# A change to a kernel

A Trainium2 kernel in Tile for eight cores. Each change is traced through the code before it is run; then its result is given, and at the end why.

## The inputs

From the reference program:

~~~python
kernel_name = 'mk_macaron_d1_jaxref_r4_3b79d4'
~~~

The reference program's inputs, by name, type and shape, before any split over the cores:

~~~text
L0_attn_x: bfloat16 [4, 1024, 256]
L0_attn_ln_g: bfloat16 [256]
L0_attn_ln_b: bfloat16 [256]
L0_attn_w_qkvb: bfloat16 [256, 1024]
L0_attn_b_qkvb: bfloat16 [1024]
L0_attn_w_out: bfloat16 [256, 256]
L0_attn_b_out: bfloat16 [256]
L0_ffn_w1_w: bfloat16 [1024, 256]
L0_ffn_w1_s: bfloat16 [1024]
L0_ffn_w2_w: bfloat16 [1024, 256]
L0_ffn_w2_s: bfloat16 [1024]
L0_ffn_h1_w: bfloat16 [1024, 1024]
L0_ffn_h1_s: bfloat16 [1024]
L0_ffn_h2_w: bfloat16 [1024, 1024]
L0_ffn_h2_s: bfloat16 [1024]
L0_ffn_w3_w: bfloat16 [256, 1024]
L0_ffn_w3_s: bfloat16 [256]
~~~

## The kernel

This version passes the check below. Parts that the changes do not touch are left out, as marked.

~~~python
import numpy as np
import concourse.bass as bass
import concourse.tile as tile
from concourse import mybir
from concourse.libnrt import (
    PhysicalAddress,
    get_dma_mask_from_physical,
    logical_to_physical_core_id,
)
from concourse.kernels.custom_comms.operand import DstId, remote_transfer
A = mybir.AluOpType
AF = mybir.ActivationFunctionType
F32 = mybir.dt.float32
BF = mybir.dt.bfloat16
POOL = mybir.EngineType.Pool
AX = mybir.AxisListType.X
T, HID, DH = 1024, 256, 1024
C = 16
NB = T // C
L = 256
NS = T // L
NT = L // 2
NBS = L // C
CH = 128
LN_EPS = 1e-5
def input_shard_spec():
    every = ("core_a", "core_b", "hbm")
    spec = {"L0_attn_x": (("core_a", "core_b"), None, None), "L0_ffn_w3_w": (None, every)}
    for nm in ("w1", "w2", "h1", "h2"):
        spec[f"L0_ffn_{nm}_w"] = (every, None)
        spec[f"L0_ffn_{nm}_s"] = (every,)
    return spec
def _pick(ps, pd, n, taken, last=False):
    free = get_dma_mask_from_physical(ps, pd) & ~taken
    es = [e for e in range(16) if free >> e & 1]
    es = es[-n:] if last else es[:n]
    assert len(es) == n
    return sum(1 << e for e in es)
HOP = {("DVE", "DVE"): 130, ("DVE", "PE"): 180, ("DVE", "ACT"): 150, ("DVE", "POOL"): 160, ("PE", "PE"): 200,
       ("PE", "ACT"): 200, ("PE", "DVE"): 200, ("ACT", "PE"): 165, ("ACT", "DVE"): 145, ("ACT", "ACT"): 145,
       ("ACT", "POOL"): 150, ("POOL", "DVE"): 75, ("POOL", "PE"): 120, ("POOL", "ACT"): 90, ("POOL", "POOL"): 60}
TICK, WARM, TOLT = 3400.0, 3500, 400
SPLIT = lambda c: True
GLUP = True
TAILW = 1.0
PRI = (10, 20, 30, 40, 50, 60, 70, 12, 32, 42, 51, 58, 72)
TOLP = 100
class Ring:
    def __init__(self, tiles):
        self.tiles, self.queue, self.next = tiles, [], 0
        self.free = [0.0] * len(tiles)
    def new(self, jump=False):
        v = Buf(self)
        v.jump = jump
        if not jump:
            self.queue.append(v)
        return v
class Buf:
    def __init__(self, ring):
        self.ring, self.slot, self.users, self.left, self.end = ring, None, 0, 0, 0.0
    def __call__(self):
        return self.ring.tiles[self.slot]
class Op:
    __slots__ = ("i", "eng", "dur", "fn", "deps", "outs", "need", "lat", "pr", "crit", "bufs", "first", "ready", "start", "end", "loose", "tol", "stg")
class Plan:
    def __init__(self):
        self.ops, self.writers, self.pr, self.crit, self.tol = [], {}, 0, False, TOLP
    def __call__(self, eng, dur, fn, r=(), w=(), lat=0, after=()):
        o = Op()
        o.i, o.eng, o.dur, o.fn, o.lat, o.pr, o.crit = len(self.ops), eng, dur, fn, lat, self.pr, self.crit
        o.deps, o.outs, o.bufs, o.first, o.ready, o.start, o.end = [], [], [], [], 0.0, None, None
        o.loose, o.tol = set(), self.tol
        seen = set()
        for k in tuple(r) + tuple(after):
            for d in (self.writers.get(k, ()) if not isinstance(k, Op) else (k,)):
                if d.i not in seen:
                    seen.add(d.i)
                    o.deps.append(d)
                    d.outs.append(o)
        for k in w:
            if isinstance(k, Buf) and k not in self.writers:
                o.first.append(k)
            if isinstance(k, Buf) and k in self.writers:
                f = self.writers[k][0]
                if f.i not in seen:
                    seen.add(f.i)
                    o.deps.append(f)
                    o.loose.add(f.i)
                    f.outs.append(o)
            self.writers.setdefault(k, []).append(o)
        for k in set(k for k in tuple(r) + tuple(w) if isinstance(k, Buf)):
            o.bufs.append(k)
            k.users += 1
        o.need = len(o.deps)
        o.stg = getattr(self, 'stg', 'init')
        self.ops.append(o)
        return o
    def use(self, b):
        self.ops[-1].bufs.append(b)
        b.users += 1
    def run(self):
        for o in self.ops:
            for b in o.bufs:
                b.left = b.users
        engs = ("PE", "DVE", "ACT", "POOL", "SP")
        free = {e: 0.0 for e in engs}
        cand = {e: [] for e in engs}
        crit = {e: [o for o in self.ops if o.crit and o.eng == e] for e in engs}
        cpos = {e: 0 for e in engs}
        for o in self.ops:
            if o.need == 0:
                cand[o.eng].append(o)
        memo = {}
        tail = {}
        for o in reversed(self.ops):
            tail[o.i] = o.dur + o.lat + max((tail[x.i] + self.link(o, x) for x in o.outs), default=0.0)
        W = TAILW
        for o in self.ops:
            o.pr = -tail[o.i] * W + o.pr * (1 - W) * 1000 if o.pr != -1 else -1e9
        def bound(o):
            if o.i in memo:
                return memo[o.i]
            t = 0.0
            for d in o.deps:
                t = max(t, (d.end if d.end is not None else bound(d) + d.dur + d.lat) + self.link(d, o))
            memo[o.i] = t
            return t
        done, order, n = 0, [], len(self.ops)
        busy = []
        while done < n:
            best = None
            memo.clear()
            for strict in (True, False):
                for e in engs:
                    cl = crit[e]
                    while cpos[e] < len(cl) and cl[cpos[e]].start is not None:
                        cpos[e] += 1
                    co = cl[cpos[e]] if cpos[e] < len(cl) else None
                    cb = max(bound(co), free[e]) if co is not None else None
                    pick = None
                    ok = []
                    for o in cand[e]:
                        t = max(o.ready, free[e])
                        bad = False
                        for b in o.first:
                            q = b.ring
                            if not b.jump and q.queue[q.next] is not b:
                                bad = True
                                break
                            m = min((f for f in q.free if f is not None), default=None)
                            if m is None:
                                bad = True
                                break
                            t = max(t, m)
                        if bad:
                            continue
                        if strict and co is not None and not o.crit and t + o.dur > cb + o.tol and t + 1200 > cb:
                            continue
                        ok.append((t, o))
                    if not ok:
                        continue
                    t0 = min(t for t, _ in ok)
                    t, o = min(((t, o) for t, o in ok if t <= t0 + 1), key=lambda x: (not x[1].crit, x[1].pr, x[1].i))
                    if best is None or t < best[0]:
                        best = (t, o)
                if best is not None:
                    break
            assert best is not None, [(e, [(o.i, o.pr) for o in c][:6]) for e, c in cand.items()]
            t, o = best
            cand[o.eng].remove(o)
            for b in o.first:
                q = b.ring
                k = min((f, i) for i, f in enumerate(q.free) if f is not None)[1]
                b.slot, q.free[k] = k, None
                q.next += not b.jump
            if o.eng == "PE":
                w = self.writers["S0"][0].end
                f = max(free["PE"], w + 200) if w is not None else t
                while t - f > 60:
                    busy = [x for x in busy if x[0] > f - TICK]
                    k = int(min((t - f) / 0.515, 320, WARM - sum(x[1] for x in busy)))
                    if k < 64:
                        if len(busy) == 0 or WARM - sum(x[1] for x in busy) >= 64:
                            break
                        f = busy[0][0] + TICK + 1
                        continue
                    d = Op()
                    d.i, d.eng, d.dur, d.lat, d.pr, d.crit, d.bufs, d.start = -1, "PE", k * 0.515, 0, 99, False, [], f
                    d.ready = f
                    d.fn = lambda k=k: self.dummy(k)
                    d.end = f + d.dur
                    order.append(d)
                    busy.append((d.end, k))
                    f = d.end
                busy.append((t + o.dur, o.dur / 0.515 * 0.9))
            o.start, o.end = t, t + o.dur + o.lat
            free[o.eng] = t + o.dur
            for b in o.bufs:
                b.left -= 1
                b.end = max(b.end, o.end)
                if b.left == 0:
                    b.ring.free[b.slot] = b.end + 180
            order.append(o)
            done += 1
            for x in o.outs:
                x.need -= 1
                x.ready = max(x.ready, o.end + self.link(o, x))
                if x.need == 0:
                    cand[x.eng].append(x)
        self.length = max(o.end for o in order)
        return sorted(order, key=lambda o: (o.start, o.i))
    @staticmethod
    def link(d, o):
        if d.eng == o.eng == "PE" or d.i in o.loose:
            return 0
        return HOP.get((d.eng, o.eng), 150)
def dve(n, mode=1):
    return (66 + n / mode) / 0.96
def act(n, bias=False):
    return (62 + n) / 1.2 + (93 if bias else 0)
def pool(n):
    return 100 + 2 * n
def pe(n, k=1):
    return k * max(25, n * 0.515)
def kernel(tc, ins, outs):
    nc = tc.nc
    V, S_, G, PE, SP = nc.vector, nc.scalar, nc.gpsimd, nc.tensor, nc.sync
    x_d, out_d = ins["L0_attn_x"], outs[0]
    def bc(ap, axis, n):
        u = ap.unsqueeze(axis)
        shape = list(u.shape)
        shape[axis] = n
        return u.to_broadcast(shape)
    r = np.arange(128)
    ident_np = np.eye(128, dtype=np.float32)
    ones_np = (r[:, None] // 16 == r[None, :] // 16).astype(np.float32)
    caus_np = (r[:, None] % 16 <= np.arange(16)[None, :]).astype(np.float32)
    const_np = np.concatenate([ident_np, ones_np, caus_np], axis=1)
    const_d = nc.inline_tensor(np.ascontiguousarray(const_np), "macaron_consts")
    from contextlib import ExitStack
    with ExitStack() as es:
        es.enter_context(nc.allow_low_precision(reason="sums are taken in fp32, only the results are bf16"))
        cst = es.enter_context(tc.tile_pool(name="cst", bufs=1))
        psc = es.enter_context(tc.tile_pool(name="psc", bufs=1, space=bass.MemoryType.PSUM))
        P = Plan()
        def t_(name, shape, dt=BF):
            return cst.tile(shape, dt, name=name)
        rings = {}
        def buf(name, n, shape, dt=BF):
            if name not in rings:
                rings[name] = Ring([t_(f"{name}_{i}", shape, dt) for i in range(n)])
            return rings[name].new()
        bankF = Ring([psc.tile([128, 512], F32, name=f"bankF{i}") for i in range(2)])
        bankP = Ring([psc.tile([128, 512], F32, name=f"bankP{i}") for i in range(2)])
        bankA = Ring([[psc.tile([128, 4, C, 8], F32, name=f"bankA{i}") for i in range(2)]])
        S_bank = psc.tile([128, 512], F32, name="S_bank")
        S_ps, spare = S_bank[:, 0:128], S_bank[:, 128:448]
        P.dummy = lambda k: PE.matmul(spare[:, 0:k], lhsT=zero[:, 0:128], rhs=zero[:, 0:k], start=False, stop=True, skip_group_check=True)
        cps = psc.tile([128, 512], F32, name="cps")
        ut_ps = cps[:, 0:128]
        W12 = t_("W12", [128, 8, 4, 128])
        WH1 = t_("WH1", [128, 8, 8, 128])
        WH2 = t_("WH2", [128, 8, 8, 128])
        W3 = t_("W3", [128, 8, 256])
        zr = [t_(f"zr{q}", [128, 2, 2, NT]) for q in range(NS)]
        orr = [t_(f"orr{q}", [128, 2, NT]) for q in range(NS)]
        gat = [t_(f"gat{q}", [128, 8, HID]) for q in range(NS)]
        def bf_ps(b, shape):
            n = int(np.prod(shape[1:]))
            v = b()[:].bitcast(BF)[:, 0:n]
            return v
        vec = t_("vec", [128, 128])
        vec2 = t_("vec2", [128, 128])
        cf = t_("cf", [128, 272], F32)
        ident, onesb, caus = t_("ident", [128, 128]), t_("onesb", [128, 128]), t_("caus", [128, 16])
        mhalf = t_("mhalf", [128, 1], F32)
        warm = t_("warm", [128, 1], F32)
        zero = t_("zero", [128, 512])
        row0 = t_("row0", [128, 128])
        xin = t_("xin", [128, NS, HID])
        wq_raw = t_("wq_raw", [128, 2, 4, 128])
        wout = t_("wout", [128, 2, HID])
        bout = t_("bout", [128, HID])
        raw = {"w1": t_("raw_w1", [128, 256]), "w2": t_("raw_w2", [128, 256]), "h1": t_("raw_h1", [128, 1024]),
               "h2": t_("raw_h2", [128, 1024]), "w3": t_("raw_w3", [128, 2, 128])}
        Tw = Ring([t_(f"Tw{i}", [128, C, C, 8]) for i in range(4)])
        def dma(eng, out, src, key, after=(), dur=380, lat=2100):
            P(eng, dur, lambda: (SP if eng == "SP" else S_).dma_start(out=out, in_=src), r=after, w=[key], lat=lat)
        V.memset(vec[:], 0.0)
        V.memset(zero[:], 0.0)
        for i in range(NS):
            if i == NS - 1:
                G.memset(gat[i][:], 0.0)
                continue
            gv = gat[i][:].rearrange("p a b -> p (a b)")
            for j in range(0, 2048, 512):
                V.tensor_scalar(gv[:, j:j + 512], zero[:], 1.0, None, A.mult)
        P("DVE", 75, lambda: V.memset(mhalf[:], -0.5), w=["vec0", "zero", "mhalf"])
        P("DVE", 600, lambda: V.memset(S_bank[:], 0.0), w=["S0"])
        P("DVE", 75, lambda: V.memset(vec2[:], 0.0), w=["vec20"])
        P("DVE", 75, lambda: V.memset(row0[:], 1.0), w=["row0"])
        P("ACT", 1400, lambda: S_.activation(warm[:], mhalf[:], AF.Gelu), r=["mhalf"], w=["warm"])
        dma("SP", cf[:], const_d[:, :], "cf")
        for i, nm in enumerate(("w1", "w2", "h1", "h2")):
            dma("ACT", vec[i:i + 1, :], ins[f"L0_ffn_{nm}_s"].rearrange("(r c) -> r c", c=128), "vec", after=["vec0"])
        dma("ACT", vec[4:6, :], ins["L0_ffn_w3_s"].rearrange("(r c) -> r c", c=128), "vec", after=["vec0"])
        for nm in ("w1", "w2", "h1", "h2"):
            dma("SP", raw[nm][:], ins[f"L0_ffn_{nm}_w"][:, :], "raw_" + nm)
        dma("SP", raw["w3"][:], ins["L0_ffn_w3_w"].rearrange("(o p) i -> p o i", p=128), "raw_w3")
        pid = SP.partition_id()
        par = pid % 2
        for q in range(NS):
            dma("SP", xin[:, q, :], x_d[0, bass.ds(par * NT + q * L, NT), :], ("x", q), dur=700)
            if q == 0:
                dma("ACT", vec2[0:2, :], ins["L0_attn_ln_g"].rearrange("(r c) -> r c", c=128), "vec2", after=["vec20"])
                dma("ACT", vec2[2:4, :], ins["L0_attn_ln_b"].rearrange("(r c) -> r c", c=128), "vec2", after=["vec20"])
                dma("SP", vec2[4:8, :], ins["L0_attn_b_qkvb"].rearrange("(s c) -> s c", c=256)[:, bass.ds(par * 128, 128)],
                    "vec2", after=["vec20"], dur=700)
                for kt in range(2):
                    dma("SP", wq_raw[:, kt], ins["L0_attn_w_qkvb"][kt * 128:(kt + 1) * 128, :]
                        .rearrange("p (s c) -> p s c", c=256)[:, :, bass.ds(par * 128, 128)], "wq_raw", dur=700)
        dma("SP", wout[:], ins["L0_attn_w_out"].rearrange("(k p) o -> p k o", p=128), "wout")
        dma("SP", bout[:], ins["L0_attn_b_out"][:].partition_broadcast(128), "bout")
        P("DVE", 135, lambda: V.tensor_copy(ident[:], cf[:, 0:128]), r=["cf"], w=["ident"])
        P.pr = 3
        P("DVE", 135, lambda: V.tensor_copy(onesb[:], cf[:, 128:256]), r=["cf"], w=["onesb"])
        P("DVE", 75, lambda: V.tensor_copy(caus[:], cf[:, 256:272]), r=["cf"], w=["caus"])
        def clear(t, k, dur):
            P("DVE", dur, lambda: V.memset(t[:], 0.0), w=[k])
        for i, t in enumerate(Tw.tiles):
            clear(t, "Tw0", 1075)
        P.pr = 0
        col = t_("col", [128, 8], F32)
        col2 = t_("col2", [128, 8], F32)
        def columns(src, dst, k, bank):
            b = bank.new()
            P("PE", 60, lambda: PE.transpose(bf_ps(b, [128, 128]), src[:], ident[:]), r=[k, "ident"], w=[b])
            P("DVE", 80, lambda: V.tensor_copy(dst[:], bf_ps(b, [128, 8])), r=[b], w=[k + "c"])
        columns(vec, col, "vec", bankF)
        mine = {"12": t_("m12", [128, 4, 128]), "h1": t_("mh1", [128, 8, 128]), "h2": t_("mh2", [128, 8, 128]),
                "3": t_("m3", [128, 2, 128])}
        def prep(nm, src_of, ci, extra, dst, halves, mk, bank):
            dgs = []
            for o, c_ in enumerate(ci):
                d = t_(f"dg_{nm}{o}", [128, 128])
                P("DVE", 165, lambda d=d, c_=c_: V.tensor_scalar(d[:], ident[:], col[:, c_:c_ + 1], float(extra), A.mult, A.mult),
                  r=["vecc", "ident"], w=["dg_" + nm])
                dgs.append(d)
            for lo, hi, eng in halves:
                b = bank.new()
                n = hi - lo
                def mm(b=b, lo=lo, hi=hi):
                    for j in range(lo, hi):
                        src, k = src_of(j)
                        PE.matmul(b()[:, (j - lo) * 128:(j - lo + 1) * 128], lhsT=src, rhs=dgs[k][:], start=True, stop=True)
                P("PE", 60 * n, mm, r=["raw_" + nm, "dg_" + nm], w=[b])
                ev = lambda b=b, lo=lo, hi=hi, n=n, eng=eng: (S_.copy if eng == "ACT" else V.tensor_copy)(
                    dst(lo, hi), b()[:, 0:n * 128])
                P(eng, act(n * 128) if eng == "ACT" else dve(n * 128), ev, r=[b], w=[mk])
        m12, m3 = mine["12"], mine["3"]
        fl = lambda t, lo, hi: t[:, lo:hi].rearrange("p a b -> p (a b)")
        prep("w1", lambda j: (raw["w1"][:, j * 128:(j + 1) * 128], 0), [0], 1.0, lambda a, b: fl(m12, a, b), [(0, 2, "ACT")], "m12", bankF)
        prep("w2", lambda j: (raw["w2"][:, j * 128:(j + 1) * 128], 0), [1], 0.5, lambda a, b: fl(m12, 2 + a, 2 + b), [(0, 2, "DVE")], "m12", bankF)
        P.pr = 1
        prep("h1", lambda j: (raw["h1"][:, j * 128:(j + 1) * 128], 0), [2], 1.0, lambda a, b: fl(mine["h1"], a, b),
             [(0, 4, "ACT"), (4, 8, "DVE")], "mh1", bankP)
        P.pr = 2
        prep("h2", lambda j: (raw["h2"][:, j * 128:(j + 1) * 128], 0), [3], 1.0, lambda a, b: fl(mine["h2"], a, b),
             [(0, 4, "ACT"), (4, 8, "DVE")], "mh2", bankP)
        prep("w3", lambda j: (raw["w3"][:, j, :], j), [4, 5], 0.5, lambda a, b: fl(m3, a, b), [(0, 2, "ACT")], "m3", bankP)
        P.pr = 4
        wq = t_("wq", [128, 2, 4, 128])
        lnb = t_("lnb", [128, 2])
        bias, biash = t_("bias", [128, 4], F32), t_("biash", [128, 1], F32)
        kbias = t_("kbias", [128, 128])
        columns(vec2, col2, "vec2", bankP)
        for kt in range(2):
            P("DVE", 330, lambda kt=kt: V.tensor_scalar(wq[:, kt], wq_raw[:, kt], col2[:, kt:kt + 1], None, A.mult),
              r=["vec2c", "wq_raw"], w=["wq"])
        P("DVE", 70, lambda: V.tensor_copy(lnb[:], col2[:, 2:4]), r=["vec2c"], w=["lnb"])
        bb_ = bankP.new()
        def bmm():
            for sg in range(4):
                for kt in range(2):
                    PE.matmul(bb_()[:, sg:sg + 1], lhsT=wq_raw[:, kt, sg, :], rhs=lnb[:, kt:kt + 1], start=kt == 0, stop=kt == 1)
        P("PE", 400, bmm, r=["lnb", "wq_raw"], w=[bb_])
        P("DVE", 75, lambda: V.tensor_tensor(bias[:], bb_()[:, 0:4], col2[:, 4:8], A.add), r=[bb_, "vec2c"], w=["bias"])
        P("DVE", 165, lambda: V.tensor_scalar(kbias[:], ident[:], bias[:, 1:2], None, A.mult), r=["bias", "ident"], w=["kbias"])
        P("DVE", 70, lambda: V.tensor_scalar(biash[:], bias[:, 3:4], 0.5, None, A.mult), r=["bias"], w=["biash"])
        qT, kT, vT = t_("qT", [128, T]), t_("kT", [128, T]), t_("vT", [128, T])
        Gc = t_("Gc", [128, NB, C])
        x1b = [t_(f"x1b{q}", [128, HID], F32) for q in range(NS)]
        oTs = [t_(f"oTs{q}", [128, 2, NT]) for q in range(NS)]
        u_last = t_("u_last", [128, C])
        ones8 = lambda: onesb[:].rearrange("p (h a) -> p h a", a=C)
        with tc.collective(replica_groups=[list(range(8))],
                           shared_outs=[t[:] for t in [W12, WH1, WH2, W3] + zr + orr + gat], sems=3 * NS + 4) as cc:
            P.pr = 0
            for i, (dst, src, mk, k, lat) in enumerate(((W12, m12, "m12", "W12", 4300), (WH1, mine["h1"], "mh1", "WH1", 7200),
                                                       (WH2, mine["h2"], "mh2", "WH2", 10500), (W3, m3, "m3", "W3", 9500))):
                d_ = dst[:].rearrange("p r a b -> p r (a b)") if k != "W3" else dst[:]
                s_ = src[:].rearrange("p a b -> p (a b)")
                P("POOL", 120, lambda d_=d_, s_=s_, i=i: cc.remote_dma_broadcast_einops(
                    d_, s_, remote_sem=cc.sems[3 * NS + i], repeat="R p f -> S p R f"), r=[mk], w=["send" + k], lat=lat)
            for i, (dst, k) in enumerate(((W12, "W12"), (WH1, "WH1"), (WH2, "WH2"), (W3, "W3"))):
                P("POOL", 60, lambda i=i, dst=dst: cc.wait_inc(cc.sems[3 * NS + i], 16, acquire=[dst[:]]), r=["send" + k], w=[k])
            def pair_send(sem, srcs, dst):
                for arm in tc.SwitchCoreId([POOL], n=128):
                    lg = arm.logical
                    me = lg & 1
                    tr, taken = [], 0
                    for d in (0, 1):
                        pd = logical_to_physical_core_id(lg - me + d, arm.node_id_4, trn_type="TRN2")
                        m = _pick(arm.pa.phys, pd, 8, taken)
                        taken |= m
                        pa = PhysicalAddress.from_phys(pd)
                        tr.append(remote_transfer(dst_ids=[DstId(rid=pa.rid, pnc=pa.pnc)], dma_engine_mask=m,
                                                  remote_sem=sem.sem, src=srcs(d), dst=dst(me)))
                    cc.remote_dma_fused(tr)
            def stats(xt, key):
                st, mv = buf("st", 2, [128, 6], F32), buf("mv", 3, [128, 2], F32)
                P("DVE", 335, lambda: V.bn_stats(st()[:], xt()), r=key, w=[st])
                P("DVE", 80, lambda: V.bn_aggr(mv()[:], st()[:]), r=[st], w=[mv])
                return mv
            def rsq(nm, v, key):
                e, o = buf(nm + "e", 2, [128, 1], F32), buf(nm + "o", 3, [128, 1], F32)
                P("DVE", 70, lambda: V.tensor_scalar(e()[:], v(), LN_EPS, None, A.add), r=key, w=[e])
                P("POOL", 505, lambda: G.tensor_tensor(o()[:], e()[:], mhalf[:, 0:1], A.pow), r=[e, "mhalf"], w=[o])
                return o
            def transp(n, nm):
                b, nT = bankP.new(jump=True), buf(nm, 2, [128, 2, 128])
                def f():
                    for kt in range(2):
                        PE.transpose(bf_ps(b, [128, 256])[:, kt * 128:(kt + 1) * 128], n()[:, kt * 128:(kt + 1) * 128], ident[:])
                P("PE", pe(128, 2), f, r=[n, "ident"], w=[b])
                P("ACT", act(256), lambda: S_.copy(nT()[:].rearrange("p a b -> p (a b)"), bf_ps(b, [128, 256])), r=[b], w=[nT])
                return nT
            def ffn(xt, key, fast):
                mv = stats(xt, key)
                rs = rsq("f", lambda: mv()[:, 1:2], [mv])
                n = buf("n", 2, [128, HID])
                P("DVE", 256, lambda: V.tensor_scalar(n()[:], xt(), mv()[:, 0:1], rs()[:], A.subtract, A.mult),
                  r=list(key) + [mv, rs], w=[n])
                nT = transp(n, "nT")
                h0 = buf("h1T", 2, [128, 8, 128])
                def glu(hf):
                    a, b = bankF.new(), (bankP.new(jump=True) if GLUP else bankF.new())
                    def mm(dst, w0, o):
                        def f():
                            for kt in range(2):
                                PE.matmul(dst()[:, o * 128:(o + 1) * 128], lhsT=W12[:, hf * 4 + o, w0 + kt, :],
                                          rhs=nT()[:, kt, :], start=kt == 0, stop=kt == 1)
                        P("PE", pe(128, 2), f, r=[nT, "W12"], w=[dst])
                    for o in range(4):
                        mm(a, 0, o)
                    for o in range(4):
                        mm(b, 2, o)
                    th, bs_, tm = buf("th", 2, [128, 512], F32), buf("bs", 2, [128, 512]), buf("tm", 2, [128, 512])
                    P("ACT", act(512), lambda: S_.activation(th()[:], a()[:], AF.Tanh, scale=0.5), r=[a], w=[th])
                    P("ACT", act(512), lambda: S_.copy(bs_()[:], b()[:]), r=[b], w=[bs_])
                    for z in range(2):
                        sl = slice(z * 256, z * 256 + 256)
                        P("DVE", dve(256), lambda sl=sl: V.scalar_tensor_tensor(tm()[:, sl], th()[:, sl], 1.0, a()[:, sl], A.add, A.mult),
                          r=[th, a], w=[tm])
                    hv = lambda: h0()[:, hf * 4:hf * 4 + 4, :].rearrange("p a b -> p (a b)")
                    if fast:
                        P("DVE", dve(512, 2), lambda: V.tensor_tensor(hv(), tm()[:], bs_()[:], A.mult), r=[tm, bs_], w=[h0])
                    else:
                        P("POOL", pool(512), lambda: G.tensor_tensor(hv(), tm()[:], bs_()[:], A.mult), r=[tm, bs_], w=[h0])
                glu(0)
                glu(1)
                def layer(nm, wt, h):
                    h2 = buf(nm + "T", 2, [128, 8, 128])
                    def half(hf):
                        a = bankF.new()
                        def mm(o, k0):
                            def f():
                                for kt in range(k0, k0 + 2):
                                    PE.matmul(a()[:, o * 128:(o + 1) * 128], lhsT=wt[:, hf * 4 + o, kt, :],
                                              rhs=h()[:, kt, :], start=kt == 0, stop=kt == 7)
                            P("PE", pe(128, 2), f, r=[h, "W" + nm], w=[a])
                        for o in range(4):
                            for k0 in (0, 2, 4, 6):
                                mm(o, k0)
                        P("ACT", act(512), lambda: S_.activation(h2()[:, hf * 4:hf * 4 + 4, :].rearrange("p a b -> p (a b)"), a()[:], AF.Gelu),
                          r=[a], w=[h2])
                    half(0)
                    half(1)
                    return h2
                h1 = layer("H1", WH1, h0)
                h = layer("H2", WH2, h1)
                y = bankF.new()
                def mm3(k0):
                    def f():
                        for kt in range(k0, k0 + 2):
                            PE.matmul(y()[:, 0:HID], lhsT=h()[:, kt, :], rhs=W3[:, kt, :], start=kt == 0, stop=kt == 7)
                    P("PE", pe(256, 2), f, r=[h, "W3"], w=[y])
                for k0 in range(0, 8, 2):
                    mm3(k0)
                return y
            def stage_f1(q):
                xt = lambda: xin[:, q, :]
                y = ffn(xt, [("x", q)], q == 0)
                x1 = buf("x1", 2, [128, HID], F32)
                P("DVE", dve(256), lambda: V.tensor_tensor(x1()[:], y()[:, 0:HID], xt(), A.add), r=[y, ("x", q)], w=[x1])
                mv = stats(lambda: x1()[:], [x1])
                r1 = rsq("a", lambda: mv()[:, 1:2], [mv])
                v2, rr = buf("v2", 2, [128, 1], F32), buf("rr", 2, [128, 1], F32)
                P("DVE", 70, lambda: V.tensor_scalar(v2()[:], mv()[:, 1:2], r1()[:], r1()[:], A.mult, A.mult), r=[mv, r1], w=[v2])
                r2 = rsq("b", lambda: v2()[:], [v2])
                P("DVE", 70, lambda: V.tensor_tensor(rr()[:], r1()[:], r2()[:], A.mult), r=[r1, r2], w=[rr])
                z = buf("z", 2, [128, HID])
                P("DVE", 330, lambda: V.tensor_scalar(z()[:], x1()[:], mv()[:, 0:1], rr()[:], A.subtract, A.mult), r=[x1, mv, rr], w=[z])
                zT = transp(z, "zT")
                P("POOL", 400, lambda: pair_send(cc.sems[q], lambda d: zT()[:], lambda me: zr[q][:, me]), r=[zT], w=[("zs", q)], lat=2300)
                P("POOL", 60, lambda: cc.wait_inc(cc.sems[q], 16, acquire=[zr[q][:]]), r=[("zs", q)], w=[("zr", q)])
                yy = buf("yy", 2, [128, HID], F32)
                P("POOL", pool(256), lambda: G.tensor_scalar(yy()[:], x1()[:], mv()[:, 0:1], r1()[:], A.subtract, A.mult), r=[x1, mv, r1], w=[yy])
                P("POOL", pool(256), lambda: G.tensor_tensor(yy()[:], yy()[:], x1()[:], A.add), r=[yy, x1], w=[yy])
                P("POOL", pool(256), lambda: G.tensor_tensor(x1b[q][:], yy()[:], bout[:], A.add), r=[yy, "bout"], w=[("x1b", q)])
            def acc_at(j):
                p = j if j >= 8 else 16 - j
                return (p - 8) // 4, (p - 8) % 4, 0 if j >= 8 else p
            kms, kxs, tws, ats = {}, {}, {}, {}
            def stage_p(c):
# ... lines 526 to 530 left out
                at = ats[c] = buf("at", 4, [128, 8, CH])
                kp = bankP.new()
                def mk():
                    PE.matmul(kp()[:, 0:128], lhsT=row0[:], rhs=kbias[:], start=True, stop=False)
                    for kt in range(2):
                        PE.matmul(kp()[:, 0:128], lhsT=zr[q][:, h, kt, :], rhs=wq[:, kt, 1, :], start=False, stop=kt == 1)
                P("PE", pe(128, 3), mk, r=[("zr", q), "wq", "kbias", "row0"], w=[kp])
                ksq, ssq, ss2, rn = buf("ksq", 2, [128, 128], F32), buf("ssq", 2, [128, 8], F32), buf("ss2", 2, [128, 8], F32), buf("rn", 2, [128, 8], F32)
                ktok = buf("ktok", 2, [128, 128])
                P("ACT", act(128, 1), lambda: S_.activation(ksq()[:], kp()[:, 0:128], AF.Square), r=[kp], w=[ksq])
                P("DVE", dve(128), lambda: V.tensor_reduce(ssq()[:], ksq()[:].rearrange("p (h d) -> p h d", d=16), AX, A.add), r=[ksq], w=[ssq])
                P("DVE", 75, lambda: V.tensor_scalar(ss2()[:], ssq()[:], 1e-12, None, A.max), r=[ssq], w=[ss2])
                P("POOL", 1620, lambda: G.tensor_tensor(rn()[:], ss2()[:], mhalf[:].to_broadcast([128, 8]), A.pow), r=[ss2, "mhalf"], w=[rn])
                P("DVE", dve(128), lambda: V.tensor_tensor(ktok()[:].rearrange("p (h d) -> p h d", d=16),
                                                           kp()[:, 0:128].rearrange("p (h d) -> p h d", d=16), bc(rn()[:], 2, 16), A.mult),
                  r=[kp, rn], w=[ktok])
                pj = bankP.new()
                def mp(i, sg):
                    def f():
                        for kt in range(2):
                            PE.matmul(pj()[:, i * 128:(i + 1) * 128], lhsT=wq[:, kt, sg, :], rhs=zr[q][:, h, kt, :], start=kt == 0, stop=kt == 1)
                    P("PE", pe(128, 2), f, r=[("zr", q), "wq"], w=[pj])
                for i, sg in enumerate((3, 2, 0)):
                    mp(i, sg)
                tb, nb = buf("tb", 2, [128, CH], F32), buf("nb", 2, [128, C, 8])
                P("ACT", act(128, 1), lambda: S_.activation(tb()[:], pj()[:, 0:128], AF.Tanh, bias=biash[:], scale=0.5), r=[pj, "biash"], w=[tb])
                P("DVE", 135, lambda: V.tensor_scalar(nb()[:], tb()[:].rearrange("p (b a) -> p a b", a=C), -0.5, -0.5, A.mult, A.add), r=[tb], w=[nb])
                P("ACT", act(128, 1), lambda: S_.activation(vT[:, cs], pj()[:, 128:256], AF.Identity, bias=bias[:, 2:3]), r=[pj, "bias"], w=[("vT", c)])
                P("ACT", act(128, 1), lambda: S_.activation(qT[:, cs], pj()[:, 256:384], AF.Identity, bias=bias[:, 0:1]), r=[pj, "bias"], w=[("qT", c)])
                tp = bankP.new()
                P("PE", pe(128), lambda: PE.transpose(bf_ps(tp, [128, 128]), ktok()[:], ident[:]), r=[ktok], w=[tp])
                kA = buf("kA", 2, [128, C, 8])
                P("DVE", dve(128), lambda: V.tensor_copy(kA()[:], bf_ps(tp, [128, 128]).rearrange("p (b a) -> p a b", a=C)), r=[tp], w=[kA])
# ... lines 564 to 567 left out
                for w in (8, 4, 2, 1):
# ... lines 569 to 581 left out
                    N = g * n * 8
# ... lines 583 to 586 left out
                        P("DVE", dve(64), lambda pv=pv, nn=nn: V.tensor_tensor(
                            Gb()[:].rearrange("p j m b -> p (j m) b")[:, C::2 * C + 2, :], pv(), nn()[:, :, 1, 0], A.mult), r=[ps, nb], w=[Gb])
                    else:
                        for gi in range(g):
                            def f(gi=gi, n=n, w=w, pv=pv, nn=nn):
                                j0 = gi * 2 * w + w
                                V.tensor_tensor(Gb()[:, j0:j0 + w, j0 - w:j0, :],
                                                pv()[:, gi * n:gi * n + n, :].rearrange("p (j m) b -> p j m b", m=w),
                                                bc(nn()[:, gi, 1], 2, w), A.mult)
                            P("DVE", dve(n * 8), f, r=[ps, nb], w=[Gb])
                P("DVE", 135, lambda: V.tensor_copy(tw()[:].rearrange("p j m b -> p (j m) b")[:, ::C + 1, :], nb()[:]), r=[nb, "Tw0"], w=[tw])
# ... lines 598 to 618 left out
                        P("DVE", dve((hi - lo) * (m + 1) * 8, 2), lambda lo=lo, hi=hi: V.tensor_tensor(
                            pv()[:, lo:hi], bc(Gb()[:, m + 1 + lo:m + 1 + hi, m, :], 2, m + 1), bc(tw()[:, m, 0:m + 1, :], 1, hi - lo), A.mult),
                            r=[Gb, tw] + ([rk[m]] if m else []), w=[pr, k_])
# ... lines 622 to 624 left out
                        def mm(j=j, n=n):
                            t, y, x = acc_at(j)
                            ks = [k_ for lo, hi, k_ in pk if lo <= j - m - 1 < hi]
                            P("PE", pe(n * (m + 1) * 8), lambda: PE.matmul(
                                acc()[t][:, y:y + n, x:x + m + 1, :], lhsT=ident[:], rhs=pv()[:, j - m - 1:j - m - 1 + n],
                                start=False, stop=True, skip_group_check=True), r=ks + [acc], w=[ak[i] for i in range(j, j + n)])
                            P.use(pr)
# ... lines 632 to 640 left out
                    P("POOL", pool(512), lambda z=z: G.tensor_tensor(
                        km()[:, z:z + 4], bc(kT[:, cs].rearrange("p (b a) -> p b a", a=C)[:, z:z + 4], 2, 8), bc(ones8(), 1, 4), A.mult),
                        r=[("kT", c), "onesb"], w=[km, ("km", c, z)])
# ... lines 644 to 646 left out
                    P("PE", pe(128), lambda i=i: PE.transpose(bf_ps(xp, [128, 1024])[:, i * 128:(i + 1) * 128], blk(i), ident[:]), r=[km, ("km", c, i // 4 * 4)], w=[xp])
# ... lines 648 to 654 left out
                    def f(i=i, n=n):
                        k_ = kms[c - 1]()[:, 7].rearrange("p h a -> p (h a)") if i == 0 else blk(i - 1)
                        PE.matmul(gps()[:, i * C:(i + 1) * C], lhsT=k_, rhs=kT[:, n * C:(n + 1) * C], start=True, stop=True)
# ... lines 658 to 667 left out
                def dg():
                    d = at()[:].rearrange("p i t -> p (i t)")
                    d = bass.AP(tensor=d.tensor, offset=d.offset, ap=[list(d.ap[0]), [CH + C, 8], [1, C]])
                    G.tensor_tensor(d, d, bc(caus[:], 1, 8), A.mult)
# ... lines 672 to 694 left out
                    P("DVE", dve(8 * hi), lambda lo=lo, hi=hi: V.tensor_tensor(pt()[:, lo:lo + 8, 0:hi], tw()[:, lo:lo + 8, 0:hi, i], bc(w[:, 0:hi], 1, 8), A.mult),
                      r=[wk_, tw] + [("Trow", c, m) for m in range(1, C)], w=[pt, ("pt", n, lo)])
                for lo, hi in ((8, 16), (0, 8)):
                    P("DVE", dve(8 * hi), lambda lo=lo, hi=hi: V.tensor_reduce(u()[:, lo:lo + 8], pt()[:, lo:lo + 8, 0:hi], AX, A.add),
                      r=[pt, ("pt", n, lo)], w=[u])
                ue = buf("ue", 2, [128, 8, C])
                us[n] = buf("us", 18, [128, 128])
                P("DVE", 135, lambda: V.tensor_tensor(ue()[:], bc(u()[:], 1, 8), ones8(), A.mult), r=[u, "onesb"], w=[ue])
# ... lines 703 to 725 left out
                def f():
                    if c > 0:
                        PE.matmul(op()[:, 0:128], lhsT=snc[c]()[:], rhs=qT[:, cs], start=True, stop=True, skip_group_check=True)
                    for i in range(8):
                        PE.matmul(op()[:, i * C:128], lhsT=vs[i]()[:], rhs=at()[:, i, i * C:], start=c == 0 and i == 0,
                                  stop=True, skip_group_check=True)
                P("PE", pe(128) * 6, f, r=vs + [at, ("at", c), ("qT", c)] + ([snc[c]] if c else []), w=[op])
                P("ACT", act(128), lambda: S_.activation(oTs[q][:, c % 2, :], op()[:, 0:128], AF.Copy, scale=-1.0), r=[op], w=[("oT", q)])
            def stage_c(c):
                P.crit = True
                for n in range(c * 8, c * 8 + 8):
                    chain(n)
                P.crit = False
            def stage_x(q):
                P("POOL", 400, lambda: pair_send(cc.sems[NS + q], lambda d: oTs[q][:, d, :], lambda me: orr[q][:, me, :]), r=[("oT", q)], w=[("os", q)], lat=2300)
                P("POOL", 60, lambda: cc.wait_inc(cc.sems[NS + q], 16, acquire=[orr[q][:]]), r=[("os", q)], w=[("or", q)])
            def stage_f2(q):
                ps = bankP.new(jump=True)
                def f():
                    for sg in range(2):
                        PE.matmul(ps()[:, 0:HID], lhsT=orr[q][:, sg, :], rhs=wout[:, sg, :], start=sg == 0, stop=sg == 1)
                P("PE", pe(256, 2), f, r=[("or", q), "wout"], w=[ps])
                x2, xo = buf("x2", 2, [128, HID], F32), buf("xo", 2, [128, HID])
                P("DVE", dve(256), lambda: V.tensor_tensor(x2()[:], ps()[:, 0:HID], x1b[q][:], A.add), r=[ps, ("x1b", q)], w=[x2])
                y = ffn(lambda: x2()[:], [x2], q == NS - 1)
                P("DVE", dve(256), lambda: V.tensor_tensor(xo()[:], y()[:, 0:HID], x2()[:], A.add), r=[y, x2], w=[xo])
                def send():
                    sem = cc.sems[2 * NS + q]
                    for arm in tc.SwitchCoreId([POOL], n=128):
                        lg = arm.logical
                        me = lg % 8
                        pd = logical_to_physical_core_id(lg - me, arm.node_id_4, trn_type="TRN2")
                        pa = PhysicalAddress.from_phys(pd)
                        m = _pick(arm.pa.phys, pd, 8, 0, last=bool(me & 1))
                        cc.remote_dma_fused([remote_transfer(dst_ids=[DstId(rid=pa.rid, pnc=pa.pnc)], dma_engine_mask=m,
                                                             remote_sem=sem.sem, src=xo()[:], dst=gat[q][:, me, :])])
                        if me == 0:
                            cc.wait_inc(sem, 64, acquire=[gat[q][:]])
                P("POOL", 2500, send, r=[xo], w=[("gat", q)])
                for b in range(4):
# ... lines 766 to 787 left out
~~~

## The check

Each version is built for the chip and then run in the instruction-level simulator with its race detector on. The run must end, and the outputs must be finite and agree with the reference within bounds. A version can fail by a data race, a semaphore race, a deadlock, NaN or inf, wrong values, a read of memory that it has not written, or a refusal by the build. The simulator fills memory that was never written with NaN and refuses most reads of bytes that still belong to an earlier tile. Tile gives a tile its slot at its first write; tiles of one tag take their slots in the order in which the code first writes them, while other ready work may be reordered; a deadlock over slots is found when the kernel is built.

## Change 1, to the kernel above

~~~diff
--- before.py
+++ after.py
@@ -102,7 +102,7 @@
         for o in self.ops:
             for b in o.bufs:
                 b.left = b.users
-        engs = ("PE", "DVE", "ACT", "POOL", "SP")
+        engs = ("PE", "DVE", "ACT", "POOL", "SP", "BC")
         free = {e: 0.0 for e in engs}
         cand = {e: [] for e in engs}
         crit = {e: [o for o in self.ops if o.crit and o.eng == e] for e in engs}
@@ -270,6 +270,7 @@
             v = b()[:].bitcast(BF)[:, 0:n]
             return v
         vec = t_("vec", [128, 128])
+        vech = t_("vech", [128, 128])
         vec2 = t_("vec2", [128, 128])
         cf = t_("cf", [128, 272], F32)
         ident, onesb, caus = t_("ident", [128, 128]), t_("onesb", [128, 128]), t_("caus", [128, 16])
@@ -287,38 +288,37 @@
         def dma(eng, out, src, key, after=(), dur=380, lat=2100):
             P(eng, dur, lambda: (SP if eng == "SP" else S_).dma_start(out=out, in_=src), r=after, w=[key], lat=lat)
         V.memset(vec[:], 0.0)
-        V.memset(zero[:], 0.0)
-        for i in range(NS):
-            if i == NS - 1:
-                G.memset(gat[i][:], 0.0)
-                continue
-            gv = gat[i][:].rearrange("p a b -> p (a b)")
-            for j in range(0, 2048, 512):
-                V.tensor_scalar(gv[:, j:j + 512], zero[:], 1.0, None, A.mult)
-        P("DVE", 75, lambda: V.memset(mhalf[:], -0.5), w=["vec0", "zero", "mhalf"])
-        P("DVE", 600, lambda: V.memset(S_bank[:], 0.0), w=["S0"])
+        V.memset(vech[:], 0.0)
+        P.pr = -1
         P("DVE", 75, lambda: V.memset(vec2[:], 0.0), w=["vec20"])
+        P("DVE", 75, lambda: V.memset(mhalf[:], -0.5), w=["mhalf"])
+        P("DVE", 140, lambda: V.memset(zero[:], 0.0), w=["zero"])
+        P("DVE", 600, lambda: V.memset(S_bank[:], 0.0), r=["zero"], w=["S0"])
         P("DVE", 75, lambda: V.memset(row0[:], 1.0), w=["row0"])
+        dma("SP", cf[:], const_d[:, :], "cf")
+        for i, nm in enumerate(("w1", "w2")):
+            dma("ACT", vec[i:i + 1, :], ins[f"L0_ffn_{nm}_s"].rearrange("(r c) -> r c", c=128), "vec")
+            dma("SP", raw[nm][:], ins[f"L0_ffn_{nm}_w"][:, :], "raw_" + nm)
+        for i, nm in enumerate(("h1", "h2")):
+            dma("ACT", vech[i:i + 1, :], ins[f"L0_ffn_{nm}_s"].rearrange("(r c) -> r c", c=128), "vech")
+        dma("ACT", vech[2:4, :], ins["L0_ffn_w3_s"].rearrange("(r c) -> r c", c=128), "vech")
         P("ACT", 1400, lambda: S_.activation(warm[:], mhalf[:], AF.Gelu), r=["mhalf"], w=["warm"])
-        dma("SP", cf[:], const_d[:, :], "cf")
-        for i, nm in enumerate(("w1", "w2", "h1", "h2")):
-            dma("ACT", vec[i:i + 1, :], ins[f"L0_ffn_{nm}_s"].rearrange("(r c) -> r c", c=128), "vec", after=["vec0"])
-        dma("ACT", vec[4:6, :], ins["L0_ffn_w3_s"].rearrange("(r c) -> r c", c=128), "vec", after=["vec0"])
-        for nm in ("w1", "w2", "h1", "h2"):
-            dma("SP", raw[nm][:], ins[f"L0_ffn_{nm}_w"][:, :], "raw_" + nm)
-        dma("SP", raw["w3"][:], ins["L0_ffn_w3_w"].rearrange("(o p) i -> p o i", p=128), "raw_w3")
         pid = SP.partition_id()
         par = pid % 2
-        for q in range(NS):
-            dma("SP", xin[:, q, :], x_d[0, bass.ds(par * NT + q * L, NT), :], ("x", q), dur=700)
-            if q == 0:
-                dma("ACT", vec2[0:2, :], ins["L0_attn_ln_g"].rearrange("(r c) -> r c", c=128), "vec2", after=["vec20"])
-                dma("ACT", vec2[2:4, :], ins["L0_attn_ln_b"].rearrange("(r c) -> r c", c=128), "vec2", after=["vec20"])
+        dma("SP", raw["h1"][:], ins["L0_ffn_h1_w"][:, :], "raw_h1", dur=760)
+        dma("SP", xin[:, 0, :], x_d[0, bass.ds(par * NT, NT), :], ("x", 0), dur=1400)
+        dma("SP", raw["h2"][:], ins["L0_ffn_h2_w"][:, :], "raw_h2")
+        dma("SP", raw["w3"][:], ins["L0_ffn_w3_w"].rearrange("(o p) i -> p o i", p=128), "raw_w3")
+        for q in range(1, NS):
+            dma("SP", xin[:, q, :], x_d[0, bass.ds(par * NT + q * L, NT), :], ("x", q), dur=470)
+            if q == 1:
+                dma("SP", vec2[0:2, :], ins["L0_attn_ln_g"].rearrange("(r c) -> r c", c=128), "vec2", after=["vec20"])
+                dma("SP", vec2[2:4, :], ins["L0_attn_ln_b"].rearrange("(r c) -> r c", c=128), "vec2", after=["vec20"])
                 dma("SP", vec2[4:8, :], ins["L0_attn_b_qkvb"].rearrange("(s c) -> s c", c=256)[:, bass.ds(par * 128, 128)],
-                    "vec2", after=["vec20"], dur=700)
+                    "vec2", after=["vec20"], dur=470)
                 for kt in range(2):
                     dma("SP", wq_raw[:, kt], ins["L0_attn_w_qkvb"][kt * 128:(kt + 1) * 128, :]
-                        .rearrange("p (s c) -> p s c", c=256)[:, :, bass.ds(par * 128, 128)], "wq_raw", dur=700)
+                        .rearrange("p (s c) -> p s c", c=256)[:, :, bass.ds(par * 128, 128)], "wq_raw", dur=630)
         dma("SP", wout[:], ins["L0_attn_w_out"].rearrange("(k p) o -> p k o", p=128), "wout")
         dma("SP", bout[:], ins["L0_attn_b_out"][:].partition_broadcast(128), "bout")
         P("DVE", 135, lambda: V.tensor_copy(ident[:], cf[:, 0:128]), r=["cf"], w=["ident"])
@@ -329,7 +329,7 @@
             P("DVE", dur, lambda: V.memset(t[:], 0.0), w=[k])
         for i, t in enumerate(Tw.tiles):
             clear(t, "Tw0", 1075)
-        P.pr = 0
+        P.pr = -1
         col = t_("col", [128, 8], F32)
         col2 = t_("col2", [128, 8], F32)
         def columns(src, dst, k, bank):
@@ -337,14 +337,15 @@
             P("PE", 60, lambda: PE.transpose(bf_ps(b, [128, 128]), src[:], ident[:]), r=[k, "ident"], w=[b])
             P("DVE", 80, lambda: V.tensor_copy(dst[:], bf_ps(b, [128, 8])), r=[b], w=[k + "c"])
         columns(vec, col, "vec", bankF)
+        colh = t_("colh", [128, 8], F32)
         mine = {"12": t_("m12", [128, 4, 128]), "h1": t_("mh1", [128, 8, 128]), "h2": t_("mh2", [128, 8, 128]),
                 "3": t_("m3", [128, 2, 128])}
-        def prep(nm, src_of, ci, extra, dst, halves, mk, bank):
+        def prep(nm, src_of, ci, extra, dst, halves, mk, bank, col=col, ck="vecc", more=()):
             dgs = []
             for o, c_ in enumerate(ci):
                 d = t_(f"dg_{nm}{o}", [128, 128])
                 P("DVE", 165, lambda d=d, c_=c_: V.tensor_scalar(d[:], ident[:], col[:, c_:c_ + 1], float(extra), A.mult, A.mult),
-                  r=["vecc", "ident"], w=["dg_" + nm])
+                  r=[ck, "ident"], w=["dg_" + nm])
                 dgs.append(d)
             for lo, hi, eng in halves:
                 b = bank.new()
@@ -356,18 +357,21 @@
                 P("PE", 60 * n, mm, r=["raw_" + nm, "dg_" + nm], w=[b])
                 ev = lambda b=b, lo=lo, hi=hi, n=n, eng=eng: (S_.copy if eng == "ACT" else V.tensor_copy)(
                     dst(lo, hi), b()[:, 0:n * 128])
-                P(eng, act(n * 128) if eng == "ACT" else dve(n * 128), ev, r=[b], w=[mk])
+                P(eng, act(n * 128) if eng == "ACT" else dve(n * 128), ev, r=[b, *more], w=[mk])
         m12, m3 = mine["12"], mine["3"]
         fl = lambda t, lo, hi: t[:, lo:hi].rearrange("p a b -> p (a b)")
         prep("w1", lambda j: (raw["w1"][:, j * 128:(j + 1) * 128], 0), [0], 1.0, lambda a, b: fl(m12, a, b), [(0, 2, "ACT")], "m12", bankF)
         prep("w2", lambda j: (raw["w2"][:, j * 128:(j + 1) * 128], 0), [1], 0.5, lambda a, b: fl(m12, 2 + a, 2 + b), [(0, 2, "DVE")], "m12", bankF)
-        P.pr = 1
-        prep("h1", lambda j: (raw["h1"][:, j * 128:(j + 1) * 128], 0), [2], 1.0, lambda a, b: fl(mine["h1"], a, b),
-             [(0, 4, "ACT"), (4, 8, "DVE")], "mh1", bankP)
-        P.pr = 2
-        prep("h2", lambda j: (raw["h2"][:, j * 128:(j + 1) * 128], 0), [3], 1.0, lambda a, b: fl(mine["h2"], a, b),
-             [(0, 4, "ACT"), (4, 8, "DVE")], "mh2", bankP)
-        prep("w3", lambda j: (raw["w3"][:, j, :], j), [4, 5], 0.5, lambda a, b: fl(m3, a, b), [(0, 2, "ACT")], "m3", bankP)
+        columns(vech, colh, "vech", bankP)
+        prep("h1", lambda j: (raw["h1"][:, j * 128:(j + 1) * 128], 0), [0], 1.0, lambda a, b: fl(mine["h1"], a, b),
+             [(0, 4, "ACT"), (4, 8, "DVE")], "mh1", bankP, colh, "vechc")
+        prep("h2", lambda j: (raw["h2"][:, j * 128:(j + 1) * 128], 0), [1], 1.0, lambda a, b: fl(mine["h2"], a, b),
+             [(0, 4, "ACT"), (4, 8, "DVE")], "mh2", bankP, colh, "vechc")
+        for q in range(NS):
+            for z in range(0, 2048, 512):
+                P("DVE", 200, lambda q=q, z=z: V.tensor_scalar(gat[q][:].rearrange("p a b -> p (a b)")[:, z:z + 512], zero[:], 1.0, None, A.mult),
+                  r=["mh2", "zero"], w=["gat0"])
+        prep("w3", lambda j: (raw["w3"][:, j, :], j), [2, 3], 0.5, lambda a, b: fl(m3, a, b), [(0, 2, "DVE")], "m3", bankP, colh, "vechc", ["gat0"])
         P.pr = 4
         wq = t_("wq", [128, 2, 4, 128])
         lnb = t_("lnb", [128, 2])
@@ -395,15 +399,19 @@
         ones8 = lambda: onesb[:].rearrange("p (h a) -> p h a", a=C)
         with tc.collective(replica_groups=[list(range(8))],
                            shared_outs=[t[:] for t in [W12, WH1, WH2, W3] + zr + orr + gat], sems=3 * NS + 4) as cc:
-            P.pr = 0
-            for i, (dst, src, mk, k, lat) in enumerate(((W12, m12, "m12", "W12", 4300), (WH1, mine["h1"], "mh1", "WH1", 7200),
-                                                       (WH2, mine["h2"], "mh2", "WH2", 10500), (W3, m3, "m3", "W3", 9500))):
+            P.pr = -1
+            P("POOL", 900, lambda: None, lat=4200, w=["entered"])
+            prev = ["entered"]
+            for i, (dst, src, mk, k, dur) in enumerate(((W12, m12, "m12", "W12", 2920), (WH1, mine["h1"], "mh1", "WH1", 5830),
+                                                       (WH2, mine["h2"], "mh2", "WH2", 5830), (W3, m3, "m3", "W3", 1460))):
                 d_ = dst[:].rearrange("p r a b -> p r (a b)") if k != "W3" else dst[:]
                 s_ = src[:].rearrange("p a b -> p (a b)")
                 P("POOL", 120, lambda d_=d_, s_=s_, i=i: cc.remote_dma_broadcast_einops(
-                    d_, s_, remote_sem=cc.sems[3 * NS + i], repeat="R p f -> S p R f"), r=[mk], w=["send" + k], lat=lat)
+                    d_, s_, remote_sem=cc.sems[3 * NS + i], repeat="R p f -> S p R f"), r=[mk] + prev, w=["send" + k], lat=300)
+                P("BC", dur, lambda: None, r=["send" + k], w=["in" + k], lat=1500)
+                prev = ["send" + k]
             for i, (dst, k) in enumerate(((W12, "W12"), (WH1, "WH1"), (WH2, "WH2"), (W3, "W3"))):
-                P("POOL", 60, lambda i=i, dst=dst: cc.wait_inc(cc.sems[3 * NS + i], 16, acquire=[dst[:]]), r=["send" + k], w=[k])
+                P("POOL", 60, lambda i=i, dst=dst: cc.wait_inc(cc.sems[3 * NS + i], 16, acquire=[dst[:]]), r=["in" + k], w=[k])
             def pair_send(sem, srcs, dst):
                 for arm in tc.SwitchCoreId([POOL], n=128):
                     lg = arm.logical
~~~

### Trace

1. The hunks in diff order.
- `engs` gains "BC", a planner-only engine name.
- New SBUF tile `vech` [128,128] bf16.
- The unplanned memset of `zero` and all clears of `gat` go. `zero`, `mhalf`, `vec2` and `S_bank` are cleared by planned DVE ops.
- Input DMAs are reordered. The h1, h2 and w3 scales land in `vech` rows 0, 1 and 2:4. The `vec2[0:4]` loads move from the ACT queue to SP.
- `P.pr` becomes -1 for setup, and new tile `colh` [128,8] appears.
- `prep` takes `col`, `ck`, `more`. h1, h2 and w3 use `colh` columns 0, 1 and 2–3, and the m3 evacuation moves from ACT to DVE.
- Sixteen planned DVE writes clear `gat[q]`, key "gat0".
- The broadcasts are chained by `prev`, "BC" placeholders sit between send and wait, and an "entered" no-op is added.

2. Scale columns. `vech` is fully zeroed by `V.memset(vech[:], 0.0)` before any planned op is emitted. DMAs then fill rows 0, 1 and 2:4; the w3 scale is 256 values, so two rows of 128. `columns(vech, colh, "vech", bankP)` transposes the whole tile and copies 8 columns. Column 0 is h1, 1 is h2, 2 and 3 are w3; the calls pass `[0]`, `[1]`, `[2, 3]`. `vec` keeps rows 0 and 1 for w1 and w2. Does any caller still use the old indices 2–5 of `col`? Every printed `prep` call is covered. The default `col=col` binds after `col` exists.

3. Dropped key "vec0". The `vec` DMAs no longer name it, but the `vec` memset comes earlier in program order on the same tile, so Tile tracks the overlap. Closed.

4. `zero` is now written by a planned op. Could a reader be emitted before it? In the printed lines the readers are the dummy matmuls and the gat clears. Dummies start only at `f = max(free["PE"], w + 200)`, with `w` the end of "S0", and S0 has `r=["zero"]`. Gat clears have `r=["mh2", "zero"]`. Emission is sorted by start, so both follow. `S_bank` is still cleared before the dummies accumulate zeros into it.

5. Planner legality. `P.pr = -1` hits `if o.pr != -1 else -1e9`, a known branch. "BC" gets entries in `free`, `cand`, `crit` and `cpos` through `engs`; `link` falls back to 150. Its function is `lambda: None`, as is that of "entered". The loop that emits the plan is left out; the printed `order` already holds dummy ops that carry just such an `fn`.

6. bankP queue: vech columns, h1 twice, h2 twice, w3, then vec2 columns, on two slots. Can it lock? Each bank is freed by its own evacuation. The w3 evacuation needs "gat0", which needs both halves of mh2; those use earlier banks. vec2 columns need a slot freed by an h2 half. No dependency runs backwards, so no cycle.

7. Gat clear operands. `gat[q]` is [128, 8, 256], flattened to 2048; slices at 0, 512, 1024 and 1536 match `zero` [128,512]. For q=0, a middle q=2 and the last q=3 the same four slices cover every byte; `q=q, z=z` bind early. bf16 SBUF to SBUF on DVE is legal.

8. The serious question: the clears formerly ran before the collective opened, and now run among its work. A peer writes `dst=gat[q][:, me, :]` on the group's core 0. Could it land before, or race with, the clear there? On core 0 the m3 evacuation reads "gat0" in the plan, so it is planned after all 16 clears, and both sit on DVE. The Trainium skill's VectorE page says the next op does not start until the pipe empties, unless it is not held; its PSUM page calls the VectorE queue strict FIFO, so m3's completion follows the clears. The Pool send of W3 reads m3, so Tile makes it wait for that DVE copy.

9. The far end. Each core does `cc.wait_inc(cc.sems[3 * NS + 3], 16, acquire=[W3])`. Eight senders must yield 16, as in the unchanged code, so 16 needs core 0's share. Then `mm3` reads W3, y feeds x1 and later `xo`, and only then `remote_dma_fused` writes gat. The chain is clear, m3, broadcast, full W3 wait, `xo`, gat write. Every sender, core 0 included, is behind it.

10. Could Tile move the m3 copy ahead of the clears, since m3 and gat share no bytes? The clears are written earlier in the program and read only `zero`, ready long before, while the m3 copy also needs its PSUM matmuls. Nothing printed makes a clear less ready than m3. One residual: if collective entry counted as an access of `gat`, clears would wait for it; how entry treats local writes to `shared_outs` is not printed.

11. Cores other than 0 receive nothing in gat. Their later reads, in left-out lines, would follow the local clears through Tile's tracking, so no unwritten read follows from the printed lines.

12. Broadcast waits. On every core the same plan puts `send` before "in" before the wait. `prev` only orders sends on Pool. Semaphore indices 3*NS+i and the count 16 are unchanged, so no wait gains another source. Since every core's send precedes its own wait in one common order, no cross-core cycle forms.

13. PSUM engines. m3 moves to DVE, which may read PSUM; bank ownership is tracked by Tile. The DMA moves are SP loads with the same shapes. SBUF growth is under half a KiB per partition.

14. Weighing: the riskiest new access is the gat clear inside the collective. It is closed by `["gat0"]` on the DVE m3 evacuation together with the W3 wait for 16 on every core. The remaining doubt is reordering by Tile, or a builder rule on local writes to shared outputs; either would most likely appear as a data race or refusal. The forecast is that the version passes.

Verdict before the run: it passes the check (chance of passing: 77 in 100).

### Result

The version passed the check.

## Why change 1 passed

A near version failed with a data race:

~~~text
concourse.bass_interp.WorkerRaceCondition: Worker process crashed during simulation: 1 (exit code 1)
Worker 1 raised bass_rust.RaceCondition: Multi-core race on gat0_120: prior op issued by core 0, current op issued by core 6 (detected on core 0)
WRITE(gat0_120) without proper synchronization with prior op WRITE(gat0_120) which is core 0 DVE instruction #33, but this WRITE is only synchronized with core 0 DVE instructions through #28.
[cut]
~~~

From that version to this one:

~~~diff
--- before.py
+++ after.py
@@ -341,5 +341,5 @@
         mine = {"12": t_("m12", [128, 4, 128]), "h1": t_("mh1", [128, 8, 128]), "h2": t_("mh2", [128, 8, 128]),
                 "3": t_("m3", [128, 2, 128])}
-        def prep(nm, src_of, ci, extra, dst, halves, mk, bank, col=col, ck="vecc"):
+        def prep(nm, src_of, ci, extra, dst, halves, mk, bank, col=col, ck="vecc", more=()):
             dgs = []
             for o, c_ in enumerate(ci):
@@ -358,5 +358,5 @@
                 ev = lambda b=b, lo=lo, hi=hi, n=n, eng=eng: (S_.copy if eng == "ACT" else V.tensor_copy)(
                     dst(lo, hi), b()[:, 0:n * 128])
-                P(eng, act(n * 128) if eng == "ACT" else dve(n * 128), ev, r=[b], w=[mk])
+                P(eng, act(n * 128) if eng == "ACT" else dve(n * 128), ev, r=[b, *more], w=[mk])
         m12, m3 = mine["12"], mine["3"]
         fl = lambda t, lo, hi: t[:, lo:hi].rearrange("p a b -> p (a b)")
@@ -368,5 +368,9 @@
         prep("h2", lambda j: (raw["h2"][:, j * 128:(j + 1) * 128], 0), [1], 1.0, lambda a, b: fl(mine["h2"], a, b),
              [(0, 4, "ACT"), (4, 8, "DVE")], "mh2", bankP, colh, "vechc")
-        prep("w3", lambda j: (raw["w3"][:, j, :], j), [2, 3], 0.5, lambda a, b: fl(m3, a, b), [(0, 2, "ACT")], "m3", bankP, colh, "vechc")
+        for q in range(NS):
+            for z in range(0, 2048, 512):
+                P("DVE", 200, lambda q=q, z=z: V.tensor_scalar(gat[q][:].rearrange("p a b -> p (a b)")[:, z:z + 512], zero[:], 1.0, None, A.mult),
+                  r=["mh2", "zero"], w=["gat0"])
+        prep("w3", lambda j: (raw["w3"][:, j, :], j), [2, 3], 0.5, lambda a, b: fl(m3, a, b), [(0, 2, "DVE")], "m3", bankP, colh, "vechc", ["gat0"])
         P.pr = 4
         wq = t_("wq", [128, 2, 4, 128])
@@ -407,10 +411,4 @@
                 P("BC", dur, lambda: None, r=["send" + k], w=["in" + k], lat=1500)
                 prev = ["send" + k]
-                if i == 1:
-                    for q in range(NS):
-                        for z in range(0, 2048, 512):
-                            P("DVE", 200, lambda q=q, z=z: V.tensor_scalar(gat[q][:].rearrange("p a b -> p (a b)")[:, z:z + 512], zero[:], 1.0, None, A.mult),
-                              r=["mh2"], w=["gat0"])
-                    prev.append("gat0")
             for i, (dst, k) in enumerate(((W12, "W12"), (WH1, "WH1"), (WH2, "WH2"), (W3, "W3"))):
                 P("POOL", 60, lambda i=i, dst=dst: cc.wait_inc(cc.sems[3 * NS + i], 16, acquire=[dst[:]]), r=["in" + k], w=[k])
~~~

The place most easily broken is the clear of `gat` on core 0, which a peer later overwrites remotely with `dst=gat[q][:, me, :]`. Both are writes to the same bytes, so the peer's write must be synchronized with core 0's DVE past the clear.

The passing code does this through data. `["gat0"]` plans the m3 evacuation after all sixteen clears, and `[(0, 2, "DVE")]` puts it on the clears' own engine. The W3 broadcast reads m3, so core 0's send waits for a DVE instruction later than the clears. The `cc.wait_inc` on W3 holds no engine itself; it makes each core's later reads of W3 wait for the count. Each of the eight senders adds 2 to it, so 16 includes core 0's share, and `xo` and the `gat` send follow from those reads.

In the near version m3 was evacuated on ACT. The clears were tied to the sends only by `prev.append("gat0")`, a key of `Plan`. That sets emission order, but the send touches no byte of `gat`, so Tile adds no wait. The message says as much: core 6's write is synchronized with core 0 DVE only through #28, while the prior write is #33, a DVE write of `gat0`; in the printed lines only the clears of `gat[0]` make one. Instruction #28 is likely the last DVE op that some send needed, such as the DVE half of mh2.

The rule, from the message, is that a remote write must be synchronized with the prior local write. That planner keys make no wait comes from the code.

The trace in hindsight. The forecast was right, and for the real cause: step 8, completed by step 9, finds the DVE copy of m3 and the full W3 count.

Step 5 is false in "dummy ops that carry just such an `fn`": their `fn` is `lambda k=k: self.dummy(k)`, which issues a matmul, not `lambda: None`. Step 1 is false in listing `mhalf` among tiles "cleared": it is set to -0.5.

Step 8's "so m3's completion follows the clears" leans on the drain, which the VectorE page calls a start-to-start gap and not a data-visibility fence. The message itself counts DVE instructions in order.

Step 12 argues from the place of each wait after its send; `wait_inc` itself holds no engine.

Step 11 rested on left-out lines, and step 5 partly on the left-out emission loop. The pass settles the doubts of steps 10 and 14 about reordering and local writes to `shared_outs` for this build. The chip was not run.

To carry over. When a local clear of a buffer that peers write is moved in among a collective's sends, check that the peers' writes depend on something that waits for the clear, as here on a send that reads data produced after the clear on the clear's own engine. A planner key that only sets emission order gives no such wait.
